# A change to a kernel

A Trainium2 kernel in raw Bass. Each change is traced through the code before it is run; then its result is given, and at the end why.

## The inputs

The reference program's inputs, by name, type and shape:

~~~text
x: float32 [6250, 256]
src: int32 [106250]
dst: int32 [106250]
edge_attr_16: float32 [106250, 16]
edge_attr_4: float32 [106250, 4]
edge_attr_64: float32 [106250, 64]
L0_gnn_W_up0: float32 [64, 64]
L0_gnn_W_up1: float32 [64, 64]
L0_gnn_M1: float32 [16, 64]
L0_gnn_M2: float32 [64, 64]
L0_gnn_M3: float32 [64, 64]
L0_gnn_M4: float32 [64, 256]
L0_gnn_W_lin0: float32 [64, 64]
L0_gnn_W_lin1: float32 [64, 64]
L0_gnn_Wsc0: float32 [64, 64]
L0_gnn_Wsc1: float32 [64, 64]
L0_gnn_Wc0: float32 [64, 5]
L0_gnn_Wc1: float32 [64, 4]
L0_gnn_WB0: float32 [64, 64]
L0_gnn_WB1: float32 [64, 64]
L0_gnn_gamma0: float32 [64]
L0_gnn_beta0: float32 [64]
L0_gnn_gamma1: float32 [64]
L1_gnn_W_src: float32 [256, 256]
L1_gnn_gamma: float32 [256]
L1_gnn_beta: float32 [256]
L2_gnn_W: float32 [256, 256]
L2_gnn_W_e: float32 [64, 256]
L2_gnn_att_src: float32 [8, 32]
L2_gnn_att_dst: float32 [8, 32]
L2_gnn_att_edge: float32 [8, 32]
L2_gnn_bias: float32 [256]
L2_gnn_gamma: float32 [256]
L2_gnn_beta: float32 [256]
L3_gnn_W: float32 [256, 256]
L3_gnn_att_src: float32 [8, 32]
L3_gnn_att_dst: float32 [8, 32]
L3_gnn_bias: float32 [256]
L3_gnn_gamma: float32 [256]
L3_gnn_beta: float32 [256]
~~~

## The kernel

This version passes the check below. Parts that the changes do not touch are left out, as marked.

~~~python
from contextlib import ExitStack
import numpy as np
import concourse.bass as bass
from concourse import mybir
F32 = mybir.dt.float32
BF16 = mybir.dt.bfloat16
I32 = mybir.dt.int32
ALU = mybir.AluOpType
ACT = mybir.ActivationFunctionType
AX = mybir.AxisListType
DVE = mybir.EngineType.DVE
PE = mybir.EngineType.PE
ds = bass.ds
P = 128
N, E, D = 6250, 106250, 256
NT = 49
LN = N - (NT - 1) * P
NP = NT * P
# ... lines 19 to 23 left out
SP_ = Z * P
C = 64
H, CH = 8, 32
HW = CH + 1
TW = H * HW
G = 7
NG = NT // G
# ... lines 31 to 34 left out
U = 16
# ... lines 36 to 38 left out
UC = 8
# ... lines 40 to 42 left out
LW = 4 * P + 1
HQ = H // 4
HD = 2 * HQ * (U + 1) + P + 1
KP = U + 16
class Count:
    def __init__(self, sem):
        self.sem, self.base, self.n = sem, 0, 0
    def inc(self, ins, by=1):
# ... lines 51 to 58 left out
    es = ExitStack()
# ... lines 60 to 109 left out
def known(eng, value):
    return value if isinstance(value, int) else eng.lower_val(value)
def reach(eng, sem, value):
    if not isinstance(value, int) or value > 0:
        eng.wait_ge(sem, value)
class Net:
    pass
def tiles(ap):
    return ap.rearrange("(t p) f -> p t f", p=P)
# ... lines 119 to 126 stand in the diff
            return es.enter_context(nc.sbuf_tensor(tag + name, shape, F32))
        KP = 2 * H
        self.ow = TW + KP if att else width
        self.w = sb("w", [P, 2, width // 2 if split else self.ow])
        self.raw = sb("raw", [P, G, 6])
# ... lines 132 to 138 stand in the diff
            self.vec = sb("vec", [P, 2, D])
            self.prod = sb("prod", [P, 2, 2, D])
            self.kept = sb("kept", [P, NT, KP])
            self.rest = sb("rest", [P, 2, NT, H])
        self.psT = es.enter_context(nc.psum_tensor(tag + "psT", [P, 2, 512], F32))
        self.psO = es.enter_context(nc.psum_tensor(tag + "psO", [P, 2, 512], F32))
        self.stores = [self.S["st0"], self.S["st1"]]
    def load(self, eng, load_weights):
# ... lines 147 to 151 left out
    def moments(self, v, t):
        nc, S, b = self.nc, self.S, t % 2
# ... lines 154 to 156 left out
        v.wait_ge(S["st"], t + 1)
        for g in range(G):
            ins = nc.vector.bn_aggr(self.mv[:, b, g, :], self.raw[:, g, :])
        ins.then_inc(S["ag"], 1)
        v.wait_ge(S["ag"], t + 1)
        nc.vector.tensor_scalar(self.var[:, b, :], self.mv[:, b, :, 1], EPS, None, ALU.add).then_inc(S["ep"], 1)
    def root(self, a, t):
        a.wait_ge(self.S["ep"], t + 1)
        self.nc.scalar.activation(self.std[:, t % 2, :], self.var[:, t % 2, :], ACT.Sqrt).then_inc(self.S["sq"], 1)
    def norm(self, v, t):
        nc, S, k, at = self.nc, self.S, self.k, slice(t * G, (t + 1) * G)
        v.wait_ge(S["sq"], t + 1)
        nc.vector.reciprocal(k.rstd[:, at], self.std[:, t % 2, :]).then_inc(S["rc"], 1)
        v.wait_ge(S["rc"], 2 * t + 1)
        nc.vector.scalar_tensor_tensor(out=k.shift[:, at], in0=self.mv[:, t % 2, :, 0], scalar=-1.0, in1=k.rstd[:, at],
                                       op0=ALU.mult, op1=ALU.mult).then_inc(S["rc"], 1)
    def work(self, a, n):
# ... lines 174 to 180 stand in the diff
            nc.scalar.activation(hv[:, C:D].rearrange("p (x c) -> p x c", x=3),
                                 xv[:, C:D].rearrange("p (c x) -> p x c", x=3), ACT.Relu, bias=sh, scale=sc
                                 ).then_inc(S["h"], 1)
        else:
            nc.scalar.activation(hv, xv, ACT.Relu, bias=sh, scale=sc).then_inc(S["h"], 1)
    def turn(self, pe, n):
# ... lines 187 to 193 stand in the diff
        eng.wait_ge(self.S["tr"], n + 1)
        reach(eng, self.S["mm"], n - 1)
        to, of = self.hT[:, n % 2, :, :].rearrange("p q c -> p (q c)"), self.psT[:, n % 2, 0:2 * P]
        if scalar:
            self.nc.scalar.activation(to, of, ACT.Copy).then_inc(self.S["ht"], 1)
        else:
            self.nc.vector.tensor_copy(to, of).then_inc(self.S["ht"], 1)
    def multiply(self, pe, n):
        nc, b = self.nc, n % 2
        pe.wait_ge(self.S["ht"], n + 1)
# ... lines 204 to 212 left out
    def evacuate(self, a, n):
        nc, S, t = self.nc, self.S, n // G
        a.wait_ge(S["mm"], n + 1)
# ... lines 216 to 227 left out
    def store(self, eng, t):
        eng.wait_ge(self.S["o"], (t + 1) * G)
# ... lines 230 to 236 stand in the diff
        nc, S, w = self.nc, self.S, self.w
        v.wait_ge(S["w"], 16 * 4)
        def of_heads(q):
            return w[:, q, 0:TW].rearrange("p (h c) -> p h c", c=HW)
        for q in range(2):
            for a in range(2):
                nc.vector.tensor_tensor(self.prod[:, q, a, :].rearrange("p (h c) -> p h c", c=CH), of_heads(q)[:, :, 0:CH],
                                        self.vec[:, a, :].rearrange("p (h c) -> p h c", c=CH), ALU.mult
                                        ).then_inc(S["sum"], 1)
        v.wait_ge(S["sum"], 4)
        for q in range(2):
            for to, a in ((of_heads(q)[:, :, CH], 0), (w[:, q, TW:TW + H], 1), (w[:, q, TW + H:TW + 2 * H], 0)):
                nc.vector.tensor_reduce(to, self.prod[:, q, a, :].rearrange("p (h c) -> p h c", c=CH), AX.X, ALU.add
                                        ).then_inc(S["fold"], 1)
# ... lines 251 to 270 left out
def prepare(nc, k, load_weights):
    names = ["ld", "pd", "fill", "pool", "lf", "cnt", "c", "tile", "step", "gx", "gs", "f", "tr", "ev", "mt", "me", "ms",
             "ml", "nx", "pn", "sc", "sl", "st", "hd", "v", "ct", "cv", "pa", "xl", "xt", "tl", "fx"]
    soft = ["gd", "gr"] + [n + str(b) for n in "ge" for b in range(3)]
    es, s = scope(nc, ["prep_" + n for n in names] + ["p0" + n for n in Projection.names],
                  [("prep_" + n, k.gathered.pop()) for n in soft])
    with es:
        S = {n: s["prep_" + n] for n in names + soft}
        def sb(name, shape, dt=F32):
            return es.enter_context(nc.sbuf_tensor("prep_" + name, shape, dt))
# ... lines 281 to 318 left out
        row = sb("row", [1, SP_])
# ... lines 320 to 332 left out
        pj = Projection(nc, k, "p0", s, es, [(k.table, 0, D), (k.skip, D, D)], 2 * D, split=True)
        block = es.enter_context(nc.Block())
        @block.sync
        def _(sp):
            rows_of = "(q r p) -> q r p"
# ... lines 338 to 434 left out
        def _(a):
            a.dma_start(k.x[:, 0:NT - 1, :], tiles(k.x_in[0:(NT - 1) * P, :])).then_inc(S["xl"], 16)
            a.wait_ge(S["fill"], 5)
            a.wait_ge(pj.S["fold"], 1)
            a.dma_start(k.x[0:LN, NT - 1, :], k.x_in[(NT - 1) * P:N, :]).then_inc(S["xt"], 16)
            pj.load(a, load_weights)
            pj.root(a, 0)
            pj.root(a, 1)
            for n in range(NT + 2):
                if n < NT:
                    pj.work(a, n)
                if n >= 2:
                    pj.evacuate(a, n - 2)
                    if (n - 2) % G == G - 1:
                        pj.store(a, (n - 2) // G)
                if n % G == 3 and 2 <= n // G + 1 < NG:
                    pj.root(a, n // G + 1)
# ... lines 452 to 470 left out
                nc.tensor.transpose(ps[2][:, 64:64 + NB], usew[:, :], k.ident[0:NB, 0:NB]).then_inc(S["tr"], 1)
# ... lines 472 to 487 left out
        def _(v):
# ... lines 489 to 492 left out
            def each(t, n, m):
                return t.unsqueeze(n).broadcast_to(m)
# ... lines 495 to 549 left out
            nc.vector.tensor_copy(relb[:, :, :], rel[:, :, :]).then_inc(S["sc"], 1)
# ... lines 551 to 593 left out
            K = U + 1
# ... lines 595 to 623 left out
def project(nc, k, tag, load_weights, weight_loads, outputs, width, att=None, self_score=False):
    es, s = scope(nc, [tag + n for n in Projection.names])
    with es:
        pj = Projection(nc, k, tag, s, es, outputs, width, att=att, self_score=self_score)
        S = pj.S
        block = es.enter_context(nc.Block())
        @block.sync
        def _(sp):
            pj.load(sp, load_weights)
            for t in range(NG):
                pj.store(sp, t)
            pj.stored(sp)
        @block.scalar
        def _(a):
            pj.root(a, 0)
            for n in range(NT + 2):
                if n < NT:
                    pj.work(a, n)
                if n >= 2:
                    pj.evacuate(a, n - 2)
                if n % G == 1 and n // G + 1 < NG:
                    pj.root(a, n // G + 1)
        @block.tensor
        def _(pe):
            pe.wait_ge(S["w"], 16 * (weight_loads + (2 if att else 0)))
            if att:
                pe.wait_ge(S["fold"], 6)
            for n in range(NT + 1):
                if n < NT:
                    pj.turn(pe, n)
                if n >= 1:
                    pj.multiply(pe, n - 1)
        @block.vector
        def _(v):
            pj.moments(v, 0)
            pj.norm(v, 0)
            pj.moments(v, 1)
            if att:
                pj.fold(v)
            for n in range(NT):
                pj.copy(v, n)
                t = n // G
                if n % G == 2 and t + 1 < NG:
                    pj.norm(v, t + 1)
                if n % G == 4 and t + 2 < NG:
                    pj.moments(v, t + 2)
                if att and n % G == 5 and t >= 1:
                    pj.keep(v, t - 1)
            if att:
                pj.keep(v, NG - 1)
                pj.scores(v)
def aggregate(nc, k, tag, w_e, att_edge):
    names = ["idx0", "idx1", "idx2", "idx3", "sel", "off", "ha", "hb", "acc", "cl", "go", "deg", "w", "wz", "v",
             "lf0", "lf1", "lf2", "lf3", "fe", "ev", "es0", "es1", "es2", "es3"]
    es, s = scope(nc, [tag + n for n in names], [(tag + n, k.gathered.pop()) for n in ("gat0", "gat1", "gat2", "gat3")])
    with es:
        S = {n: s[tag + n] for n in names + ["gat0", "gat1", "gat2", "gat3"]}
        def sb(name, shape, dt=F32):
            return es.enter_context(nc.sbuf_tensor(tag + name, shape, dt))
        def pt(name, shape):
            return es.enter_context(nc.psum_tensor(tag + name, shape, F32))
# ... lines 685 to 690 left out
        sel = [sb(f"sel{b}", [P, U2, P]) for b in range(4)]
# ... lines 692 to 696 left out
        fold = sb("fold", [P, H])
# ... lines 698 to 701 left out
        block = es.enter_context(nc.Block())
# ... lines 703 to 717 left out
        def _(sp):
            for o in (0, 1):
                sp.dma_start(we[o * C:(o + 1) * C, :], w_e).then_inc(S["w"], 16)
            sp.dma_start(av[:, :], att_edge.rearrange("h c -> (h c)").partition_broadcast(P)).then_inc(S["w"], 16)
            def load(t, c, i, left):
                b, n = c % 4, turns(c, i)
                if later(n):
                    sp.wait_ge(r_sem[b], n * per)
                sp.dma_start(idx[b][:, :], k.src_of[:, ds(t * U2, U2)]).then_inc(i_sem[b], 16)
                if left and later(n):
                    sp.wait_ge(S["ha"], t - 3)
                if left and not (isinstance(t, int) and t == NF - 1):
                    sp.dma_start(f[b][:, :, :], tiles(k.attr[ds(t * (EU * P), EU * P), :])).then_inc(f_sem[b], 16)
                elif left:
                    whole = FT - t * EU
                    sp.dma_start(f[b][:, 0:whole, :], tiles(k.attr[t * EU * P:FT * P, :])).then_inc(f_sem[b], 16)
                    sp.dma_start(f[b][0:LE, whole, :], k.attr[FT * P:E, :]).then_inc(f_sem[b], 16)
            eras(sp, load)
        @block.gpsimd
        def _(g):
            def gather(t, c, i, left):
                b, n = c % 4, turns(c, i)
                g.wait_ge(i_sem[b], n * 16 + 16)
                for u in range(U2):
                    if u % Q == 0:
                        if later(n):
                            g.wait_ge(S["hb" if u else "ha"], t - 1)
                        g.sem_inc(S["go"], 1)
                    g.indirect_dma_start(rows[b][:, u, 0:D], None, k.table,
                                         bass.IndirectOffsetOnAxis(ap=idx[b][:, u:u + 1], axis=0)
                                         ).then_inc(r_sem[b], 16)
            eras(g, gather)
# ... lines 750 to 863 left out
def convolve(nc, k, tag):
# ... lines 865 to 867 left out
    es, s = scope(nc, [tag + n for n in names], [(tag + n, k.gathered.pop()) for n in gats])
    QB = UC // 2
    EC = QB * P
    with es:
        S = {n: s[tag + n] for n in names + gats}
        def sb(name, shape, dt=F32):
            return es.enter_context(nc.sbuf_tensor(tag + name, shape, dt))
        def pt(name, shape):
            return es.enter_context(nc.psum_tensor(tag + name, shape, F32))
        idx = [sb(f"idx{b}", [P, UC], I32) for b in range(2)]
        rbf = [sb(f"rbf{b}", [P, UC, 16]) for b in range(2)]
        sh = [sb(f"sh{b}", [P, UC, 4]) for b in range(2)]
        rows = [sb(f"rows{b}", [P, 2, 4, D]) for b in range(2)]
        sel = [sb(f"sel{b}", [P, UC, P]) for b in range(2)]
# ... lines 882 to 893 left out
        psT = pt("psT", [P, 2, 2, 2, D])
        psA = pt("psA", [P, 2, 2, D])
        block = es.enter_context(nc.Block())
# ... lines 897 to 915 left out
        def _(sp):
            for b in range(2):
                sp.dma_start(idx[b][:, :], k.src_of[:, b * UC:(b + 1) * UC]).then_inc(i_sem[b], 16)
                rbf_load(sp, b, b)
            sp.wait_ge(S["wf"], 3)
            for n in range(UC):
                sp.dma_start(m1[n * 16:(n + 1) * 16, n // 2, n % 2 * C:(n % 2 + 1) * C], k.w["M1"]).then_inc(S["w"], 16)
            def load(t, b, i):
                if later(i):
                    for m in range(2):
                        sp.wait_ge(g_sem[b][m], i * 64)
                    sp.dma_start(idx[b][:, :], k.src_of[:, ds(t * UC, UC)]).then_inc(i_sem[b], 16)
                if later(i):
                    sp.wait_ge(S["sk"], (t - 1) * 2)
                sp.dma_start(sh[b][:, :, :], k.sh_steps[ds(t * UC, UC), :].rearrange("t (e f) -> e t f", f=4)
                             ).then_inc(ls_sem[b], 16)
            pairs(sp, NBC, load)
        @block.gpsimd
        def _(g):
            for w in (m1, m2, m3):
                g.memset(w[:], 0.0).then_inc(S["wf"], 1)
            def gather(t, b, i):
                g.wait_ge(i_sem[b], i * 16 + 16)
                for m in range(2):
                    if later(i):
                        g.wait_ge(S["x"], t * 2 + (m - 3))
                        g.wait_ge(S["tp"], t * 2 + (m - 1))
                    g.sem_inc(S["go"], 1)
                    for n in range(4):
                        g.indirect_dma_start(rows[b][:, m, place(n), :], None, k.table,
                                             bass.IndirectOffsetOnAxis(ap=idx[b][:, 4 * m + n:4 * m + n + 1], axis=0)
                                             ).then_inc(g_sem[b][m], 16)
            pairs(g, NBC, gather)
        @block.scalar
        def _(a):
# ... lines 951 to 960 left out
            def spread(t, b, i, m):
# ... lines 962 to 965 left out
                for n in range(4):
                    row = rows[b][:, m, place(n), :].rearrange("p (k c) -> p k c", c=C)
# ... lines 968 to 971 left out
            def scale(t, b, i, m):
                a.wait_ge(S["tp"], t * 2 + (m + 1))
                reach(a, S["msg"], t * 2 + (m - 1))
                for n in range(4):
                    of = psT[:, m, n % 2, n // 2, :].rearrange("p (k c) -> p k c", c=C)[:, 0:3:2, :]
                    ins = nc.scalar.activation(tps[:, m, place(n), :, :], of, ACT.Copy,
                                               scale=sh[b][:, 4 * m + n, 0:1])
# ... lines 979 to 1014 left out
        def _(pe):
# ... lines 1016 to 1022 left out
            def layer(q, t, b):
# ... lines 1024 to 1086 left out
        def _(v):
# ... lines 1088 to 1118 left out
                nc.vector.tensor_tensor(pr[:, 0, :, 0, :], pr[:, 0, :, 0, :], zs[:, :, 0, :], ALU.add).then_inc(S["msg"], 1)
# ... lines 1120 to 1123 left out
            def add(t, m, at):
                for q in range(2):
                    v.wait_ge(S["mm"], t * 4 + (2 * m + q + 1))
                    for u in range(2):
                        ready = known(v, t * UC + (4 * m + 2 * q + u))
                        to = wide(k.acc[:, ds(at[2 * q + u], 1), 0:D])
# ... lines 1130 to 1149 left out
def contract(nc, k, tag):
    names = ["w", "skip0", "skip1", "tr", "at", "lin", "a", "sq", "c", "b", "out", "o", "vs", "pt", "pq"]
    es, s = scope(nc, [tag + n for n in names])
    with es:
        S = {n: s[tag + n] for n in names}
        def sb(name, shape):
            return es.enter_context(nc.sbuf_tensor(tag + name, shape, F32))
        def pt(name, shape):
            return es.enter_context(nc.psum_tensor(tag + name, shape, F32))
# ... lines 1159 to 1166 left out
        sq = sb("sq", [P, 2, 3, 512])
# ... lines 1168 to 1172 left out
        psT = pt("psT", [P, 2, 512])
        psL = pt("psL", [P, 4, 512])
        psO = pt("psO", [P, 2, 512])
        block = es.enter_context(nc.Block())
# ... lines 1177 to 1184 left out
        def shape(g):
            return slice(0, C * len(halves(g))), slice(0, P * len(four(g, 0)))
        @block.sync
        def _(sp):
            for h in range(2):
                for q in range(2):
                    sp.dma_start(wl[sides[h], q, :], k.w["W_lin1" if h or q else "W_lin0"]).then_inc(S["w"], 16)
                sp.dma_start(c0[sides[h], :], k.w["Wc0"]).then_inc(S["w"], 16)
            for g in range(NQ):
                reach(sp, S["o"], 2 * (g - 1))
                n = min(8, NT - 8 * g)
                sp.dma_start(skip[g % 2][:, 0:n, :], tiles(k.skip[8 * g * P:(8 * g + n) * P, :])
                             ).then_inc(skips[g % 2], 16)
# ... lines 1198 to 1278 left out
        def _(g_):
            for n in range(2 * (NQ - 1)):
                g_.wait_ge(S["o"], n // 2 * 2 + 2)
                sums, of = k.parts[:, :, 0:C], k.acc[:, 4 * n:4 * n + 4, 0:C]
# ... lines 1283 to 1297 left out
        def _(v):
# ... lines 1299 to 1305 left out
            def polynomials(g):
# ... lines 1307 to 1309 left out
                def of(c, n):
# ... lines 1311 to 1327 left out
                stt(B[rows, b, 0, cols], w, of(c0, 2), p0, ALU.mult, ALU.add).then_inc(S["b"], 1)
# ... lines 1329 to 1339 left out
            for g in range(NQ + 1):
                if g < NQ:
                    polynomials(g)
                if g >= 1:
                    for jj in parts(g - 1):
# ... lines 1345 to 1351 stand in the diff
    es, s = scope(nc, [tag + n for n in names] + [ptag + n for n in Projection.names], [] if vectors else [(f"{tag}g{b}", k.gathered.pop()) for b in range(2)])
    with es:
        S = {n: s[tag + n] for n in names}
        if not vectors:
            S |= {f"g{b}": s[f"{tag}g{b}"] for b in range(2)}
        def sb(name, shape):
            return es.enter_context(nc.sbuf_tensor(tag + name, shape, F32))
        score = [] if vectors else [sb(f"score{b}", [P, H * P]) for b in range(2)]
        gamma = sb("gamma", [P, D])
        beta = sb("beta", [P, D])
        mean = sb("mean", [P, D])
        scale = sb("scale", [P, D])
        std = sb("std", [P, D])
        h = None if vectors else sb("h", [P, 2, G, D])
        sq = sb("sq", [P, 2, G, D])
# ... lines 1367 to 1373 stand in the diff
        def row(t):
            return k.acc[:, t, 0:D]
        def each(vector):
            return vector.unsqueeze(1).broadcast_to([P, G, vector.shape[1]])
        wd = C if vectors else D
        @block.sync
        def _(sp):
            for dst, parts in ((gamma, gammas), (beta, betas)):
                for off, a in parts:
                    sp.dma_start(dst[:, off:off + a.shape[0]], a.partition_broadcast(P)).then_inc(S["row"], 16)
            pj.load(sp, load_weights)
            if not vectors:
                for m in range(Z):
                    b = m % 2
                    sp.wait_ge(S[f"g{b}"], 16 * (m // 2 + 1))
                    sp.dma_start(k.edge_steps[m * P:(m + 1) * P, :], score[b][:, :]).then_inc(S[f"e{b}"], 16)
# ... lines 1390 to 1395 stand in the diff
            @block.gpsimd
            def _(g):
                g.wait_ge(S["row"], 16 * (len(gammas) + len(betas)))
                for t in range(NG):
                    x = k.x[:, t * G:(t + 1) * G, 0:C]
                    g.tensor_tensor(x, x, each(beta[:, 0:C]), ALU.add).then_inc(S["u"], 1)
        else:
            @block.gpsimd
            def _(g):
                for m in range(Z):
                    b = m % 2
                    reach(g, S[f"e{b}"], 16 * (m // 2))
                    g.indirect_dma_start(score[b][:, :], None, k.edge_tab,
                                         bass.IndirectOffsetOnAxis(ap=k.tile_of[:, m:m + 1], axis=0)
                                         ).then_inc(S[f"g{b}"], 16)
        @block.scalar
        def _(a):
            if not vectors:
                def again(t, b, i):
                    reach(a, S["y"], t - 1)
                    for g in range(G):
                        n = t * G + g
                        ins = nc.scalar.activation(h[:, b, g, :], k.x[:, n, :], ACT.Relu,
                                                   bias=k.shift[:, n:n + 1], scale=k.rstd[:, n:n + 1])
# ... lines 1420 to 1478 left out
        def _(v):
# ... lines 1480 to 1525 left out
            def residual(t, b, i):
                v.wait_ge(S["t"], t + 1)
                if not vectors:
                    nc.vector.tensor_tensor(tt[:, b], tt[:, b], each(beta[:, :]), ALU.add).then_inc(S["u"], 1)
                v.wait_ge(S["u"], t + 1)
                x = k.x[:, t * G:(t + 1) * G, :]
                if vectors:
                    nc.vector.tensor_tensor(x[:, :, 0:C], x[:, :, 0:C], tt[:, b, :, 0:C], ALU.add)
                    xv = x[:, :, C:D].rearrange("p g (c x) -> p g x c", x=3)
                    nc.vector.tensor_tensor(xv, xv, tt[:, b, :, C:D].rearrange("p g (x c) -> p g x c", x=3),
                                            ALU.add).then_inc(S["x"], 1)
                else:
                    nc.vector.scalar_tensor_tensor(out=x, in0=tt[:, b], scalar=0.0, in1=x, op0=ALU.max,
                                                   op1=ALU.add).then_inc(S["x"], 1)
            apply(0, 0, 0)
            for t in range(NG + 3):
                if t + 1 < NG:
                    apply(t + 1, (t + 1) % 2, (t + 1) // 2)
                if t < NG:
                    residual(t, t % 2, t // 2)
# ... lines 1546 to 1548 left out
                    pj.norm(v, t - 1)
                if att and t >= 3:
# ... lines 1551 to 1560 stand in the diff
        RW = TW + (H if own else 0)
        K = U + 1
        HU = H * U
        Q = U // 4
        HALF = RW // 2
        def sb(name, shape, dt=F32):
            return es.enter_context(nc.sbuf_tensor(tag + name, shape, dt))
        def pt(name, shape):
            return es.enter_context(nc.psum_tensor(tag + name, shape, F32))
# ... lines 1570 to 1577 left out
        sel = sb("sel", [P, U, P])
        z = sb("z", [P, H, U])
        zz = sb("zz", [HU, P])
        sc = sb("sc", [HU, P])
# ... lines 1582 to 1584 left out
        mx = sb("mx", [HU, P])
# ... lines 1586 to 1588 left out
        of = sb("of", [P, HQ, K])
        ob = sb("ob", [P, HQ, K])
        cf = sb("cf", [HU, 32])
        cb = sb("cb", [HU, 32])
        arg = sb("arg", [P, HQ])
# ... lines 1594 to 1599 stand in the diff
        psT = pt("psT", [HU, 512])
        psA = pt("psA", [P, 2, 3, 512])
        block = es.enter_context(nc.Block())
# ... lines 1603 to 1607 left out
        nextp, last = slice(1, P + 1), slice(3 * P + 1, LW)
# ... lines 1609 to 1612 left out
        def _(sp):
# ... lines 1614 to 1617 left out
            def load(t, b, i):
# ... lines 1619 to 1625 left out
                sp.dma_start(ln[b][:, 0:LU], k.lines[ds(t * U, U), 0:LU].unsqueeze(0).broadcast_to([H, U, LU])
                             ).then_inc(lns[b], 16)
                if edge:
                    sp.dma_start(ae[b][:, :], k.edge_steps[ds(t * U, U), :].rearrange("u (h e) -> h u e", h=H)
                                 ).then_inc(aes[b], 16)
                if later(i):
# ... lines 1632 to 1637 stand in the diff
            def gather(t, b, i):
                g.wait_ge(ix[b], i * 16 + 16)
                behind = {0: (S["dt"], t - 1), 5: (S["zt"], t), 9: (S["q1"], t - 1), 14: (S["dt"], t)}
                for u in range(U):
                    if u in behind:
                        reach(g, *behind[u])
                        g.sem_inc(S["go"], 1)
                    g.indirect_dma_start(rows[b][:, u, 0:TW], None, k.sender_rows,
                                         bass.IndirectOffsetOnAxis(ap=idx[b][:, u:u + 1], axis=0)
                                         ).then_inc(gas[b], 16)
            triples(g, NB, gather)
        @block.tensor
        def _(pe):
# ... lines 1651 to 1661 left out
            def sums(t, b, q):
# ... lines 1663 to 1667 left out
                to = psA[:, q % 2]
# ... lines 1669 to 1718 left out
        def _(a):
            def one_hot(t, half):
# ... lines 1721 to 1723 left out
                for u in range(u0, u0 + U // 2):
                    ins = nc.scalar.activation(sel[:, u, :], k.iota[:, :], ACT.Abs, bias=k.dst_in[:, ds(t * U + u, 1)],
                                               scale=-1.0)
# ... lines 1727 to 1730 left out
            def body(t, b, i):
# ... lines 1732 to 1742 left out
                nc.scalar.activation(psT[:, turned], psT[:, turned], ACT.Exp).then_inc(S["w"], 1)
# ... lines 1744 to 1747 left out
        def _(v):
            for t_ in (tb, of):
                nc.vector.memset(t_[:, :, :], LOW).then_inc(S["init"], 1)
            for q in range(4):
                nc.vector.tensor_scalar(quad[:, q:q + 1], k.lane[:, 0:1], float(32 * q), None, ALU.is_equal
# ... lines 1753 to 1758 stand in the diff
                nc.vector.tensor_scalar(oneT[:, :], bc[:, :], k.lane[:, 0:1], None, ALU.is_equal
                                        ).then_inc(S["oh"], 1)
# ... lines 1761 to 1838 left out
            def add(t, at, q):
                summed(v, t, q)
                of = psA[:, q % 2]
                for n in range(Q):
                    u = q * Q + n
                    ready = known(v, t * U + u if u else t + 1)
                    to = wide(k.acc[:, ds(at[u], 1), :])
                    if n == 3:
                        ins = nc.vector.tensor_tensor(to, to, of[:, 2, 0:RW], ALU.add)
                    else:
                        to = to.rearrange("p (o d) -> p o d", o=2)
                        ins = nc.vector.tensor_tensor(to, to, of[:, 0:2, n * HALF:(n + 1) * HALF], ALU.add)
                    if u:
                        ins._wait_ge(S["acc"], ready)
                    else:
                        ins._wait_ge(S["rs"], ready)
                    ins.then_inc(S["acc"], 1)
            def rescale(t, at):
                v.wait_ge(S["w"], t + 1)
                v.wait_ge(S["acc"], t * U)
                to = wide(k.acc[:, ds(at[U], 1), 0:TW]).rearrange("p (h c) -> p h c", c=HW)
                nc.vector.scalar_tensor_tensor(out=to, in0=psT[:, factor].unsqueeze(2).broadcast_to([P, H, HW]),
                                               scalar=1.0, in1=to, op0=ALU.add, op1=ALU.mult).then_inc(S["rs"], 1)
            def tiles_of(t):
                return nc.values_load_multi_w_load_instructions(
                    k.node_of[0:1, ds(t * KP, K)], engines=[DVE], min_val=0, max_val=NT - 1,
                    skip_runtime_bounds_check_because="made in prepare() from counts of at most NT - 1")[1]
            def body(t, b, i):
                first = isinstance(t, int) and t == 0
                last_one = isinstance(t, int) and t == NB - 1
# ... lines 1869 to 1877 stand in the diff
                if not first:
                    add(t - 1, at, 0)
# ... lines 1880 to 1893 left out
            triples(v, NB, body)
            at = tiles_of(NB - 1)
# ... lines 1896 to 1913 stand in the diff
        y = sb("y", [P, 2, G, D])
        raw = sb("raw", [P, G, 6])
# ... lines 1916 to 1920 left out
        if own:
            mine = sb("mine", [P, 2, G, TW])
            alone = sb("alone", [P, NT])
            last = sb("last", [P, NT, H])
            top = sb("top", [P, NT, H])
            ex = sb("ex", [P, 2, NT, H])
        psY = es.enter_context(nc.psum_tensor(tag + "psY", [P, 2, NK, 2, D], F32))
        block = es.enter_context(nc.Block())
# ... lines 1929 to 1931 left out
        def spread(per_node, t):
            return per_node[:, group(t), :].unsqueeze(3).broadcast_to([P, G, H, CH])
        def by_head(t):
            return t.rearrange("p g (h c) -> p g h c", c=CH)
        def each(row):
# ... lines 1937 to 1951 stand in the diff
                    n = min((t + 1) * G, NT - 1)
                    sp.dma_start(tiles(out[t * G * P:n * P, :]), k.x[:, t * G:n, :]).then_inc(S[f"s{t % 2}"], 16)
# ... lines 1954 to 1965 stand in the diff
                    w = two.stop - two.start
# ... lines 1967 to 1991 stand in the diff
                reach(a, S["x"], t - 1)
                for g in range(G):
                    ins = nc.scalar.activation(y[:, t % 2, g, :], psY[:, t % 2, g // 2, g % 2, :], ACT.Identity,
                                               bias=shf[:, t % 2, g:g + 1], scale=rst[:, t % 2, g:g + 1])
                ins.then_inc(S["n"], 1)
        @block.vector
        def _(v):
            if own:
# ... lines 2000 to 2010 left out
                v.wait_ge(S["ex"], 1)
# ... lines 2012 to 2014 left out
                step(nc.vector.tensor_tensor(ex[:, :], ex[:, :], rden[:, :, :].unsqueeze(1).broadcast_to([P, 2, NT, H]),
                                             ALU.mult))
                factor = ex[:, 0]
            else:
                nc.vector.tensor_scalar(rden[:, :, :], sums[:, :, :, CH], 1e-16, None, ALU.add).then_inc(S["d"], 1)
                v.wait_ge(S["d"], 1)
# ... lines 2021 to 2027 stand in the diff
                    v.wait_ge(S[f"ld{t % 2}"], 16 * (t // 2 + 1))
                    nc.vector.tensor_tensor(by_head(h[:, t % 2]), mine[:, t % 2].rearrange(
                        "p g (h c) -> p g h c", c=HW)[:, :, :, 0:CH], spread(ex[:, 1], t), ALU.mult).then_inc(S["h"], 1)
                nc.vector.tensor_tensor(by_head(m[:, t % 2]), sums[:, group(t), :, 0:CH], spread(factor, t), ALU.mult
                                        ).then_inc(S["t"], 1)
            def moments(t):
                for g in range(G):
                    if g % 2 == 0:
                        v.wait_ge(S["y"], t * NK + g // 2 + 1)
                    ins = nc.vector.bn_stats(raw[:, g, :], psY[:, t % 2, g // 2, g % 2, :])
                ins.then_inc(S["sa"], 1)
                v.wait_ge(S["sa"], t + 1)
                for g in range(G):
                    ins = nc.vector.bn_aggr(mv[:, t % 2, g, :], raw[:, g, :])
                ins.then_inc(S["ag"], 1)
                v.wait_ge(S["ag"], t + 1)
                nc.vector.tensor_scalar(var[:, t % 2, :], mv[:, t % 2, :, 1], EPS, None, ALU.add).then_inc(S["ep"], 1)
            def scale(t):
                v.wait_ge(S["sq"], t + 1)
                nc.vector.reciprocal(rst[:, t % 2, :], std[:, t % 2, :]).then_inc(S["ag2"], 1)
                v.wait_ge(S["ag2"], t + 1)
                nc.vector.scalar_tensor_tensor(out=shf[:, t % 2, :], in0=mv[:, t % 2, :, 0], scalar=-1.0,
                                               in1=rst[:, t % 2, :], op0=ALU.mult, op1=ALU.mult).then_inc(S["sh"], 1)
            def finish(t):
# ... lines 2052 to 2061 stand in the diff
            for t in range(NG + 1):
                if t + 1 < NG:
# ... lines 2064 to 2071 left out
def build(nc, ins, out):
    k = Net()
    k.x_in, k.src, k.dst = ins["x"], ins["src"], ins["dst"]
    k.rbf, k.sh, k.attr = ins["edge_attr_16"], ins["edge_attr_4"], ins["edge_attr_64"]
    w0 = {n[7:]: a for n, a in ins.items() if n.startswith("L0_")}
    k.w = w0
    def dram(name, shape, dt=F32):
        return nc.dram_tensor(name, shape, dt).ap()
# ... lines 2080 to 2082 left out
    k.sh_steps = dram("sh_steps", [SP_, P * 4])
    k.edge_tab = dram("edge_tab", [ET + 1, H * P])
    k.edge_steps = dram("edge_steps", [SP_, H * P])
    k.dst_rows = dram("dst_rows", [SP_, P], BF16)
    k.lines = dram("lines", [SP_, LW], BF16)
    k.heads = dram("heads", [NB, HD])
    k.meta = dram("meta", [6, SP_])
# ... lines 2090 to 2095 stand in the diff
        k.gathered = [es.enter_context(nc.semaphore(f"gathered{b}")) for b in range(24)]
        k.x = sb("x_nodes", [P, NT, D])
# ... lines 2098 to 2104 left out
        k.ones = sb("ones", [P, P])
        k.iota = sb("iota", [P, P])
        k.lane = sb("lane", [P, 1])
        k.rstd = sb("rstd", [P, NT])
# ... lines 2109 to 2115 stand in the diff
                    for m, name in enumerate(("W_up", "Wsc")):
                        sp.dma_start(w[o * C:(o + 1) * C, q, m * 128 + o * C:m * 128 + (o + 1) * C],
# ... lines 2118 to 2128 left out
        with nc.sbuf_tensor("acc0", [P, NT, D], F32) as k.acc:
            convolve(nc, k, "c0")
            with nc.sbuf_tensor("parts", [P, 4, D], F32) as k.parts, nc.sbuf_tensor("last_sq", [P, D - C], F32) as k.last_sq:
                contract(nc, k, "t0")
                batch_norm(nc, k, "b0", [(0, w0["gamma0"])] + [(C * n, w0["gamma1"]) for n in (1, 2, 3)],
                           [(0, w0["beta0"])], True, "p1", plain, [(k.table, 0, D)])
        with nc.sbuf_tensor("acc1", [P, NT, D + 2], F32) as k.acc:
# ... lines 2136 to 2151 stand in the diff
    nc = bacc.Bacc("TRN2", target_bir_lowering=False, num_devices=1)
    arrays, aps = {}, {}
    for name, a in inputs.items():
        a = np.ascontiguousarray(a)
        arrays[f"in_{name}"] = a
        aps[name] = nc.dram_tensor(f"in_{name}", a.shape, mybir.dt.from_np(a.dtype), kind="ExternalInput").ap()
# ... lines 2158 to 2160 left out
~~~

## The check

Each version is built for the chip and then run in the instruction-level simulator with its race detector on. The run must end, and the outputs must be finite and agree with the reference within bounds. A version can fail by a data race, a semaphore race, a deadlock, NaN or inf, wrong values, a read of memory that it has not written, or a refusal by the build. The simulator fills memory that was never written with NaN and refuses most reads of bytes that still belong to an earlier tile. The race detector takes semaphore waits and drains, with what follows from them, as order. Queue order serves between TensorE's matmuls and transposes, except in the row-tile case below; on another engine it does not order a compute instruction's write after an earlier compute instruction's read, whatever the distance. It also counts as data races, when nothing orders them, two engines on one PSUM bank and 32-partition quadrant, reads included; two matmuls from different row tiles of one tiling mode into one bank and quadrant; and two Pool instructions in which different Q7 cores both read or both write the same 16 partitions, the cores being counted from each operand's start partition. A wait on an engine's compute instruction covers its earlier compute instructions. Most reads of SBUF or PSUM bytes last written under another tensor's name are refused, padding included.

## Change 1, to the kernel above

~~~diff
--- before.py
+++ after.py
@@ -119,8 +119,10 @@
 def wide(t):
     return t.rearrange("p a d -> p (a d)")
 class Projection:
-    names = ["w", "fold", "st", "ag", "ep", "sq", "rc", "h", "tr", "ht", "mm", "o", "st0", "st1", "kp", "sum", "sc"]
-    def __init__(self, nc, k, tag, s, es, outputs, width, split=False, att=None, self_score=False):
+    names = ["w", "fold", "st", "ag", "ep", "sq", "rc", "h", "tr", "ht", "mm", "o", "st0", "st1", "kp", "sum", "sc", "hs0",
+             "hs1"]
+    def __init__(self, nc, k, tag, s, es, outputs, width, split=False, att=None, self_score=False, keep_h=None):
+        self.keep_h, self.deep = keep_h, 2 if keep_h is None else 2 * G
         self.nc, self.k, self.outputs, self.split, self.att, self.self_score = nc, k, outputs, split, att, self_score
         self.S = {n: s[tag + n] for n in self.names}
         def sb(name, shape):
@@ -132,7 +134,7 @@
         self.mv = sb("mv", [P, 2, G, 2])
         self.var = sb("var", [P, 2, G])
         self.std = sb("std", [P, 2, G])
-        self.h = sb("hh", [P, 2, D])
+        self.h = sb("hh", [P, self.deep, D])
         self.hT = sb("hT", [P, 2, 2, P])
         self.o = sb("o", [P, 2, G, self.ow])
         if att:
@@ -174,7 +176,9 @@
         nc, S, k = self.nc, self.S, self.k
         a.wait_ge(S["rc"], 2 * (n // G) + 2)
         reach(a, S["tr"], n - 1)
-        hv, xv = self.h[:, n % 2, :], k.x[:, n, :]
+        if self.keep_h is not None and n % G == 0:
+            reach(a, S[f"hs{n // G % 2}"], n // G // 2 * 16)
+        hv, xv = self.h[:, n % self.deep, :], k.x[:, n, :]
         sc, sh = k.rstd[:, n:n + 1], k.shift[:, n:n + 1]
         if self.split:
             nc.scalar.activation(hv[:, 0:C], xv[:, 0:C], ACT.Relu, bias=sh, scale=sc)
@@ -187,7 +191,7 @@
         pe.wait_ge(self.S["h"], n + 1)
         reach(pe, self.S["ht"], n - 1)
         for q in range(2):
-            ins = self.nc.tensor.transpose(self.psT[:, n % 2, q * P:(q + 1) * P], self.h[:, n % 2, q * P:(q + 1) * P],
+            ins = self.nc.tensor.transpose(self.psT[:, n % 2, q * P:(q + 1) * P], self.h[:, n % self.deep, q * P:(q + 1) * P],
                                            self.k.ident[:, :])
         ins.then_inc(self.S["tr"], 1)
     def copy(self, eng, n, scalar=False):
@@ -230,7 +234,14 @@
         for table, off, wd in self.outputs:
             eng.dma_start(tiles(table[t * G * P:(t + 1) * G * P, :]), self.o[:, t % 2, :, off:off + wd]
                           ).then_inc(self.stores[t % 2], 16)
+    def store_h(self, eng, t):
+        eng.wait_ge(self.S["h"], (t + 1) * G)
+        eng.dma_start(tiles(self.keep_h[t * G * P:(t + 1) * G * P, :]), self.h[:, t % 2 * G:(t % 2 + 1) * G, :]
+                      ).then_inc(self.S[f"hs{t % 2}"], 16)
     def stored(self, eng):
+        if self.keep_h is not None:
+            for b in range(2):
+                eng.wait_ge(self.S[f"hs{b}"], 16 * ((NG + 1 - b) // 2))
         for b in range(2):
             eng.wait_ge(self.stores[b], 16 * len(self.outputs) * ((NG + 1 - b) // 2))
     def fold(self, v):
@@ -1345,7 +1356,7 @@
                         if jj >= 1 or g == NQ:
                             finish(g - 1, jj)
             v.wait_ge(S["o"], 2 * (NQ - 1) + 1)
-def batch_norm(nc, k, tag, gammas, betas, vectors, ptag, load_weights, outputs, att=None):
+def batch_norm(nc, k, tag, gammas, betas, vectors, ptag, load_weights, outputs, att=None, keep_h=None):
     names = ["row", "deg", "h", "y", "sum", "m", "d", "sq", "sum2", "r", "sd", "t", "u", "x"]
     if not vectors:
         names += ["e0", "e1"]
@@ -1367,7 +1378,7 @@
         tt = sq
         rdeg = sb("rdeg", [P, NT])
         ps = es.enter_context(nc.psum_tensor(tag + "ps", [P, 2, 512], F32))
-        pj = Projection(nc, k, ptag, s, es, outputs, D, att=att)
+        pj = Projection(nc, k, ptag, s, es, outputs, D, att=att, keep_h=keep_h)
         block = es.enter_context(nc.Block())
         def group(t):
             return k.acc[:, t * G:(t + 1) * G, 0:D]
@@ -1390,6 +1401,8 @@
                 sp.wait_ge(S["e0"], 16 * 4)
                 sp.wait_ge(S["e1"], 16 * 3)
             for t in range(NG):
+                if keep_h is not None:
+                    pj.store_h(sp, t)
                 pj.store(sp, t)
             pj.stored(sp)
         if vectors:
@@ -1551,10 +1564,10 @@
                     pj.keep(v, t - 3)
             if att:
                 pj.scores(v)
-def gat(nc, k, tag, edge, own):
+def gat(nc, k, tag, edge, own, beta):
     names = ["ix0", "ix1", "ix2", "ln0", "ln1", "ln2", "hd0", "hd1", "hd2", "ae0", "ae1", "ae2", "bc",
              "init", "oh", "z", "zt", "loc", "q0", "q1", "q2", "lev", "arg", "rt", "al", "rs", "d", "dt", "w",
-             "msg", "sel", "acc", "c", "v", "mx", "go", "sp"]
+             "msg", "sel", "acc", "c", "v", "mx", "go", "sp", "be", "xb"]
     es, s = scope(nc, [tag + n for n in names], [(tag + f"ga{b}", k.gathered.pop()) for b in range(3)])
     with es:
         S = {n: s[tag + n] for n in names + ["ga0", "ga1", "ga2"]}
@@ -1594,6 +1607,7 @@
         al = sb("al", [P, HQ])
         ratio = sb("ratio", [P, 4, HQ])
         quad = sb("quad", [P, 4])
+        beta_row = sb("beta", [P, D])
         if own:
             me = sb("me", [HU, P])
         psE = pt("psE", [P, 512])
@@ -1632,6 +1646,7 @@
                     sp.wait_ge(S["dt"], t - 2)
                 sp.dma_start(hd[b][:, :], k.heads[ds(t, 1), :].broadcast_to([P, HD])).then_inc(hds[b], 16)
             indices(0, 0, 0)
+            sp.dma_start(beta_row[:, :], beta.partition_broadcast(P)).then_inc(S["be"], 16)
             triples(sp, NB, load)
         @block.gpsimd
         def _(g):
@@ -1753,6 +1768,11 @@
                                         ).then_inc(S["init"], 1)
             nc.vector.memset(k.acc[:, :, :], 0.0).then_inc(S["init"], 1)
             v.wait_ge(S["init"], 7)
+            def shifted(t):
+                x = k.x[:, t * G:(t + 1) * G, :]
+                nc.vector.tensor_tensor(x, x, beta_row[:, :].unsqueeze(1).broadcast_to([P, G, D]), ALU.add
+                                        ).then_inc(S["xb"], 1)
+            v.wait_ge(S["be"], 16)
             def transpose_hot(t, b, i):
                 v.wait_ge(S["bc"], t * 16 + 16)
                 reach(v, S["sp"], t)
@@ -1869,9 +1889,13 @@
                 after, more = (b + 1) % 3, i + (b + 1) // 3
                 if first:
                     transpose_hot(0, 0, 0)
+                    for n in range(5):
+                        shifted(n)
                     score(0, 0, 0)
                 else:
                     at = tiles_of(t - 1)
+                    if isinstance(t, int) and t <= 2:
+                        shifted(t + 4)
                 if not last_one:
                     transpose_hot(t + 1, after, more)
                 within(t, b, i)
@@ -1896,18 +1920,23 @@
             for q in range(4):
                 add(NB - 1, at, q)
             v.wait_ge(S["acc"], ST)
-def attend(nc, k, tag, bias, gamma, beta, own, out=None):
-    names = ["row", "ld0", "ld1", "h", "d", "ex", "t", "y", "sa", "ag", "ep", "sq", "sh", "n", "u", "x", "s0", "s1", "ag2", "gm"]
+            v.wait_ge(S["xb"], NG)
+def attend(nc, k, tag, bias, gamma, own, out=None):
+    names = ["row", "ld0", "ld1", "h", "d", "ex", "t", "y", "sa", "ag", "ep", "sq", "sh", "n", "x", "s0", "s1", "ag2", "gm",
+             "bl", "bp", "b3"]
     es, s = scope(nc, [tag + n for n in names])
     with es:
         S = {n: s[tag + n] for n in names}
-        def sb(name, shape):
-            return es.enter_context(nc.sbuf_tensor(tag + name, shape, F32))
+        def sb(name, shape, dt=F32):
+            return es.enter_context(nc.sbuf_tensor(tag + name, shape, dt))
         AWD = TW + (H if own else 0)
         NK = (G + 1) // 2
-        bias_row = sb("bias", [1, 2, D])
+        bias_row = sb("bias", [1, D])
+        bias_rest = sb("bias_rest", [1, 2, D])
+        bias_part = sb("bias_part", [1, 3, D], BF16)
+        bias_three = sb("bias_three", [3, 2, D], BF16)
+        ones_three = sb("ones_three", [3, P], BF16)
         gamma_row = sb("gamma", [P, D])
-        beta_row = sb("beta", [P, D])
         rden = sb("rden", [P, NT, H])
         m = sb("m", [P, 2, G, D])
         h = sb("h", [P, 2, G, D])
@@ -1937,15 +1966,25 @@
             return row[:, :].unsqueeze(1).broadcast_to([P, G, D])
         @block.sync
         def _(sp):
-            for n in range(2):
-                sp.dma_start(bias_row[0:1, n, :], bias.unsqueeze(0)).then_inc(S["row"], 16)
-            for dst, a in ((gamma_row, gamma), (beta_row, beta)):
-                sp.dma_start(dst[:, :], a.partition_broadcast(P)).then_inc(S["row"], 16)
-            for t in range(NG):
+            sp.dma_start(bias_row[0:1, :], bias.unsqueeze(0)).then_inc(S["bl"], 16)
+            def rows_of(t):
                 if own:
                     reach(sp, S["h"], t - 1)
                     sp.dma_start(mine[:, t % 2], tiles(k.sender_rows[t * G * P:(t + 1) * G * P, :])
                                  ).then_inc(S[f"ld{t % 2}"], 16)
+                else:
+                    reach(sp, S["y"], (t - 1) * NK)
+                    sp.dma_start(h[:, t % 2], tiles(k.h_rows[t * G * P:(t + 1) * G * P, :])
+                                 ).then_inc(S[f"ld{t % 2}"], 16)
+            rows_of(0)
+            sp.dma_start(gamma_row[:, :], gamma.partition_broadcast(P)).then_inc(S["row"], 16)
+            rows_of(1)
+            sp.wait_ge(S["bp"], 6)
+            for n in range(3):
+                sp.dma_start(bias_three[n:n + 1, :, :], bias_part[0:1, n, :].unsqueeze(1).broadcast_to([1, 2, D])
+                             ).then_inc(S["b3"], 16)
+            for t in range(2, NG):
+                rows_of(t)
             if out is not None:
                 for t in range(NG):
                     sp.wait_ge(S["x"], t + 1)
@@ -1954,12 +1993,27 @@
                 sp.dma_start(out[(NT - 1) * P:N, :], k.x[0:LN, NT - 1, :]).then_inc(S["s1"], 16)
                 sp.wait_ge(S["s0"], 16 * 4)
                 sp.wait_ge(S["s1"], 16 * 4)
+        @block.gpsimd
+        def _(g):
+            g.memset(ones_three[:, :], 1.0).then_inc(S["bp"], 1)
+            g.wait_ge(S["bl"], 16)
+            of = bias_row[:, :]
+            for n in range(3):
+                g.tensor_copy(bias_part[:, n, :], of).then_inc(S["bp"], 1)
+                g.wait_ge(S["bp"], 2 * n + 2)
+                if n < 2:
+                    g.tensor_tensor(bias_rest[:, n, :], of, bias_part[:, n, :], ALU.subtract).then_inc(S["bp"], 1)
+                    g.wait_ge(S["bp"], 2 * n + 3)
+                    of = bias_rest[:, n, :]
         @block.tensor
         def _(pe):
-            pe.wait_ge(S["row"], 64)
+            pe.wait_ge(S["b3"], 48)
             for t in range(NG):
                 pe.wait_ge(S["t"], t + 1)
-                pe.wait_ge(S["h"], t + 1)
+                if own:
+                    pe.wait_ge(S["h"], t + 1)
+                else:
+                    pe.wait_ge(S[f"ld{t % 2}"], 16 * (t // 2 + 1))
                 reach(pe, S["n"], t - 1)
                 for n in range(NK):
                     two = slice(2 * n, min(2 * n + 2, G))
@@ -1967,25 +2021,14 @@
                     to = psY[:, t % 2, n, 0:w, :].rearrange("p g d -> p (g d)")
                     nc.tensor.matmul(to, k.ident[:, :], wide(m[:, t % 2, two, :]), start=True, stop=False)
                     nc.tensor.matmul(to, k.ident[:, :], wide(h[:, t % 2, two, :]), start=False, stop=False)
-                    nc.tensor.matmul(to, k.ones[0:1, :], wide(bias_row[0:1, 0:w, :]), start=False, stop=True
+                    nc.tensor.matmul(to, ones_three[:, :], wide(bias_three[:, 0:w, :]), start=False, stop=True
                                      ).then_inc(S["y"], 1)
         @block.scalar
         def _(a):
             if own:
                 a.wait_ge(S["d"], 5)
                 nc.scalar.activation(ex[:, :, :, :], ex[:, :, :, :], ACT.Exp).then_inc(S["ex"], 1)
-            def residual(t):
-                reach(a, S["y"], (t - 1) * NK)
-                for g in range(G):
-                    n = t * G + g
-                    ins = nc.scalar.activation(h[:, t % 2, g, :], k.x[:, n, :], ACT.Relu, bias=k.shift[:, n:n + 1],
-                                               scale=k.rstd[:, n:n + 1])
-                ins.then_inc(S["h"], 1)
-            if not own:
-                residual(0)
             for t in range(NG):
-                if t + 1 < NG and not own:
-                    residual(t + 1)
                 a.wait_ge(S["ep"], t + 1)
                 nc.scalar.activation(std[:, t % 2, :], var[:, t % 2, :], ACT.Sqrt).then_inc(S["sq"], 1)
                 a.wait_ge(S["sh"], t + 1)
@@ -2021,7 +2064,7 @@
                 nc.vector.reciprocal(rden[:, :, :], rden[:, :, :]).then_inc(S["d"], 1)
                 v.wait_ge(S["d"], 2)
                 factor = rden
-            v.wait_ge(S["row"], 64)
+            v.wait_ge(S["row"], 16)
             def mean(t):
                 reach(v, S["y"], (t - 1) * NK)
                 if own:
@@ -2052,10 +2095,6 @@
                 v.wait_ge(S["n"], t + 1)
                 yt, xt = y[:, t % 2], k.x[:, group(t), :]
                 nc.vector.tensor_tensor(yt, yt, each(gamma_row), ALU.mult).then_inc(S["gm"], 1)
-                if not own:
-                    v.wait_ge(S["h"], t + 1)
-                nc.vector.tensor_tensor(xt, xt, each(beta_row), ALU.add).then_inc(S["u"], 1)
-                v.wait_ge(S["u"], t + 1)
                 v.wait_ge(S["gm"], t + 1)
                 nc.vector.tensor_tensor(xt, xt, yt, ALU.add).then_inc(S["x"], 1)
             mean(0)
@@ -2090,6 +2129,7 @@
     k.table = dram("rows", [NP, D])
     k.skip = dram("skip", [NP, D])
     k.sender_rows = dram("sender_rows", [NP, TW])
+    k.h_rows = dram("h_rows", [NP, D])
     with ExitStack() as es:
         def sb(name, shape, dt=F32):
             return es.enter_context(nc.sbuf_tensor(name, shape, dt))
@@ -2109,7 +2149,6 @@
         k.shift = sb("shift", [P, NT])
         k.deg = sb("deg", [P, NT])
         k.recv = sb("recv", [P, NT, 3 * H], BF16)
-        k.own = sb("own", [P, NT, H])
         def weights0(sp, w, sem):
             for q in range(2):
                 for o, n in ((0, 0 if q == 0 else 1), (1, 1)):
@@ -2136,16 +2175,17 @@
             aggregate(nc, k, "g1", ins["L2_gnn_W_e"], ins["L2_gnn_att_edge"])
             batch_norm(nc, k, "b1", [(0, ins["L1_gnn_gamma"])], [(0, ins["L1_gnn_beta"])], False, "p2",
                        by_heads("L2_gnn_W"), [(k.sender_rows, 0, TW)],
-                       att=(ins["L2_gnn_att_src"], ins["L2_gnn_att_dst"]))
+                       att=(ins["L2_gnn_att_src"], ins["L2_gnn_att_dst"]), keep_h=k.h_rows)
         for layer in (2, 3):
             g = {n[7:]: a for n, a in ins.items() if n.startswith(f"L{layer}_")}
             last = layer == 3
             if last:
+                k.own = sb("own", [P, NT, H])
                 project(nc, k, "p3", by_heads("L3_gnn_W"), 2, [(k.sender_rows, 0, TW)], None,
                         att=(g["att_src"], g["att_dst"]), self_score=True)
             with nc.sbuf_tensor(f"acc{layer}", [P, NT, TW + (H if last else 0)], F32) as k.acc:
-                gat(nc, k, f"g{layer}", edge=not last, own=last)
-                attend(nc, k, f"a{layer}", g["bias"], g["gamma"], g["beta"], own=last, out=out if last else None)
+                gat(nc, k, f"g{layer}", edge=not last, own=last, beta=g["beta"])
+                attend(nc, k, f"a{layer}", g["bias"], g["gamma"], own=last, out=out if last else None)
 def kernel(**inputs):
     import concourse.bacc as bacc
     from concourse.bass_utils import run_bass_kernel_spmd
~~~

### Trace

1. Hunks in order.
   - Projection: semaphores `hs0`, `hs1`; `deep` is 2 or 14; `hh` becomes `[P, deep, D]`.
   - `work` and `turn`: index `n % self.deep`, plus a guard on `hs`. `store_h` is added, and `stored` gains the `hs` waits.
   - `batch_norm`: passes `keep_h` and issues `store_h` before `store`.
   - `gat`: semaphores `be`, `xb`, tensor `beta_row`, one DMA, `shifted` seven times over `k.x`, final waits.
   - `attend`: loses `beta_row`, `u` and scalar `residual`; gains `bias_rest`, `bias_part`, `bias_three`, `ones_three`, semaphores `bl`, `bp`, `b3`, a Pool block, and loads of `k.h_rows` into `h`.
   - `build`: DRAM `h_rows`; `k.own` moves into layer 3; arguments change.

2. Is the 14-slot ring overwritten while a store reads it? `store_h(t)` waits `h >= (t+1)*G`, so t=0 waits 7 and reads slots 0..6, and t=1 waits 14 and reads 7..13. `work(14)` writes slot 0 after `hs0 >= 14//7//2*16 = 16`, the whole of store 0. Tiles 15..20 follow on the same engine behind that wait. `work(21)` waits `hs1 >= 16`; `work(42)` (t=6) waits `hs0 >= 48`, stores 0, 2 and 4. The slot's PE read is older still: `tr >= n-1` covers tile n-14. Both sides use `n % self.deep`. With `keep_h=None`, deep is 2 and the old indices return.

3. Can two stores mix on one `hs`? Store 2 needs `h >= 21`, which needs `work(14)`, which needed `hs0 >= 16`. So only one is in flight per semaphore. The Trainium skill's DMA page says only the full count means landed, and every wait is for a full multiple. `stored` waits 64 and 48: four even and three odd groups.

4. Does sync close a cycle? `store_h(t)` stands behind `store(t-1)`, which needs `o >= 7t`. `work(7(t+2))` needs `store_h(t)`. Evacuation of tile 7t-1 comes many tiles before that work, so nothing waits on itself. The scalar loop of b1 is left out, but this distance is about two groups.

5. Are the stored values the old residual? `work` without split gives Relu(x*rstd+shift), the formula of removed `residual`, with the same per-node operands. All 49 tiles are stored, padding included, to `[NP, D]` F32. The load uses the same `tiles` order. `k.h_rows` is written in b1, waited in `stored`, and read in a2 two blocks later.

6. Beta now enters `k.x` in `gat`. Does something need unshifted x afterwards? In layer 2 `h` comes from DRAM, and p3 takes its statistics after `attend`. In layer 3, p3 ran before `gat`. Old `finish` added beta once and then yt; the new code adds beta in `gat` and yt in `finish`, the same sum.

7. Do seven `shifted` calls really occur? At t=0, five (0..4). In the else branch, integer t=1 gives 5 and integer t=2 gives 6. If `triples` passed a loop value for t=2, the wait `xb >= 7` would hang. `triples` is left out, but `load` uses `if later(i)` with i = 0 for t=0,1,2, and those first trips must differ in Python from later ones, so three unrolled integer trips are indicated. Each call covers its own seven tiles, with both inputs on partition 0. `be >= 16` orders the beta row first. No printed line in `gat` otherwise touches `k.x`.

8. Pool chain. Memset gives bp=1. n=0: copy 2, wait 2, subtract 3, wait 3. n=1: copy 4, wait 4, subtract 5, wait 5, then `of = bias_rest[:, 1]`. n=2: copy 6, wait 6. Index 2 of `bias_rest` is never used. All increments are from one engine. Operands start at partition 0, so each partition stays on its own core. All are in SBUF. `bias_row` is written before `bl >= 16`.

9. Does the reshaped bias reach PE complete? Sync waits `bp >= 6`, then issues three bf16-to-bf16 DMAs of `[1, 2, D]` into partitions 0, 1, 2. Source repetition is allowed, destinations are disjoint, and no cast happens on HWDGE. PE waits `b3 >= 48`, all three. `ones_three` is covered through bp → DMA → b3. The matmul contracts 3 partitions, `[3,128]` with `[3, w*256]`, w=2 or 1, at most 512 columns into one bank. The sum of three bf16 parts restores the fp32 bias to about its precision. It has `start=False`, so it adds to the group that the identity matmul began.

10. `h` buffer in a2. `rows_of(t)` waits `y >= (t-1)*4`: at t=2, y>=4 means tile group 0's matmuls are done; at t=6, y>=20. PE waits `ld{t%2} >= 16*(t//2+1)`: 16, 16, 32, ..., 64. Load t+2 cannot start until group t's matmuls ran, so no mixed count. Could sync block? `rows_of(0)`, gamma and `rows_of(1)` have no effective wait; bp depends only on the bias DMA issued first; b3 is issued before `rows_of(2)` needs y. No cycle. In layer 3, `mine` is still guarded by `h >= t-1`.

11. Removed waits. The vector wait on `h` protected x from the scalar reader; that reader is gone. `u` ordered the beta add, gone too. `gm >= t+1` still stands before the read of yt, and `x` still frees y for scalar. `row` falls from four loads to one, and its visible waiter says 16.

12. Space. b1 gains 12288 bytes and drops 1568 for `own`. Visible b1 tensors add to about 190 KB: x 50176, acc 50568, score 8192, h, sq and hh 43008, o 15680, and smaller ones. The global tensors partly stand in left-out lines, so the total cannot be formed; it looks close to the limit of about 208 KiB. `gat` grows by 1024. `k.own` in layer 3 is allocated before p3, which writes it; `self_score` is false in b1, though the keeping lines are left out.

13. Forecast: no fault found. The riskiest new access is the overwrite of `hh` against the h store, closed by `reach(a, S[f"hs{n // G % 2}"], n // G // 2 * 16)`. What remains is SBUF room in b1 and the unseen body of `triples`. The version is expected to pass.

Verdict before the run: it passes the check (chance of passing: 83 in 100).

### Result

The version passed the check. It also gave the right result on a Trainium2 chip.

## Why change 1 passed

A near version deadlocked:

~~~text
DeadlockException: Deadlock detected!
simulate(): machine quiescent with 5 timeline(s) still parked — deadlock:
  The program has branches, so an instruction said to be still to come may never run.
  Core 0: DVE is stuck at I-14958 (UnconditionalBranch, just after kernel.py:1867): g2xb (Sem202) is 5 and must be >= 7. Everything found on this core that adds to it has run; DVE I-13355 (TensorTensor, kernel.py:1773) is the last in program order.
[cut]
~~~

From that version to this one:

~~~diff
--- before.py
+++ after.py
@@ -1890,11 +1890,11 @@
                 if first:
                     transpose_hot(0, 0, 0)
-                    for n in range(4):
+                    for n in range(5):
                         shifted(n)
                     score(0, 0, 0)
                 else:
                     at = tiles_of(t - 1)
-                    if isinstance(t, int) and t < 4 - b:
-                        shifted(t + 3)
+                    if isinstance(t, int) and t <= 2:
+                        shifted(t + 4)
                 if not last_one:
                     transpose_hot(t + 1, after, more)
~~~

The most fragile point is the count behind `v.wait_ge(S["xb"], NG)`, where NG is 7 and each `shifted` call adds one. `for n in range(5)` makes five calls in the first trip. `if isinstance(t, int) and t <= 2:` then calls `shifted(t + 4)` for groups 5 and 6 at t = 1 and t = 2, which makes seven.

The near version made four calls first and used `t < 4 - b` with `shifted(t + 3)`. Taking b as t modulo 3, t = 1 gives 1 < 3 and adds group 4. At t = 2 the test is 2 < 2, so group 5 is skipped. At t = 3 it would be 3 < 4, but the message reports `g2xb` at 5 with all its increments run. That fits t = 3 no longer being a Python int. Groups 5 and 6 were never shifted, and DVE waited for 7 for ever.

The deciding rule is in the code: a call guarded by `isinstance(t, int)` is issued only in trips unrolled in Python, so its increments must all fall there. The passing run shows that t = 1 and t = 2 are such trips, since it met the wait for 7. Among the waits that close the other new accesses are those on `h`, `hs`, `ld`, `y`, `bl`, `bp`, `b3` and `be`.

The trace in hindsight. The forecast was right. Step 7 decided it: it counted five calls plus two and named the hang that too few calls would cause at the wait for 7. The near version hung at that wait, though at t = 2 it was the guard `t < 4 - b` that skipped the call, not a missing integer trip. Step 7 inferred the integer trips from `later(i)` while `triples` is left out; the run settles that. Step 12 could not total the memory of b1; the build settles that it fits. Step 4 rested on the left-out scalar loop of b1; the run met no deadlock. The chip gave the right result as well.

To carry over. When one-time work is spread over the first trips of a partly unrolled loop under an `isinstance(t, int)` guard, list the integer trips, evaluate the guard for each, and check that the calls cover every group and sum to the final semaphore wait.
